# A change to a kernel

A Trainium2 kernel in raw Bass for eight cores. Each change is traced through the code before it is run; then its result is given, and at the end why.

## The inputs

From the reference program:

~~~python
kernel_name = 'mk_macaron_d1_jaxref_2048_2e7bca'
~~~

The reference program's inputs, by name, type and shape, before any split over the cores:

~~~text
L0_attn_u: float32 [4, 4096, 2048]
L0_attn_A_factors: float32 [8, 2, 2]
L0_attn_W_b_rank: float32 [2048, 64]
L0_attn_W_b_state: float32 [64, 256]
L0_attn_W_c_rank: float32 [256, 64]
L0_attn_W_c_model: float32 [64, 2048]
L0_attn_D_vec: float32 [2048]
L0_ffn_SU_ug: float32 [2048]
L0_ffn_SU_dp: float32 [8192]
L0_ffn_Wscale_ug: float32 [16384]
L0_ffn_Wscale_dp: float32 [2048]
L0_ffn_W_up: float32 [8192, 2048]
L0_ffn_W_gate: float32 [8192, 2048]
L0_ffn_W_down: float32 [2048, 8192]
~~~

## The kernel

This version passes the check below. Parts that the changes do not touch are left out, as marked.

~~~python
import contextlib
import numpy as np
import concourse.bass as bass
import concourse.mybir as mybir
from concourse.bass_utils import run_bass_kernel_spmd
F32 = mybir.dt.float32
BF16 = mybir.dt.bfloat16
AF = mybir.ActivationFunctionType
OP = mybir.AluOpType
D = 2048
TOK = 2048
NS = 4
SC = 512
NKT = 16
II = 8192
NIT = 64
PB = 256
# ... lines 18 to 24 stand in the diff
_NC_CACHE = {}
def _had(n):
    h = np.array([[1.0]], dtype=np.float32)
    while h.shape[0] < n:
        h = np.block([[h, h], [h, -h]])
    return np.ascontiguousarray(h.astype(np.float32))
class Prog:
# ... lines 32 to 36 left out
    def tok(self, sem):
        return (sem, self.cnt.get(id(sem), 0))
    def _waits(self, eng, toks):
        ws = []
        for t in toks:
            if t is None:
# ... lines 43 to 47 left out
            assert val <= self.cnt.get(id(sem), 0)
            key = (eng, id(sem))
            if val > self.seen.get(key, 0):
                self.seen[key] = val
                ws.append((sem, val))
        return ws
    def st(self, eng, fn, waits=(), inc=True):
        ws = self._waits(eng, waits)
        if not inc:
            self.steps[eng].append((fn, ws, None))
            return None
        sem = self.sem[eng]
        self.cnt[id(sem)] = self.cnt.get(id(sem), 0) + 1
        self.steps[eng].append((fn, ws, (sem, 1)))
        return self.tok(sem)
    def dma(self, eng, sem, out, in_, waits=()):
        ws = self._waits(eng, [self.tok(sem)] + list(waits))
        self.cnt[id(sem)] = self.cnt.get(id(sem), 0) + 16
        self.steps[eng].append(
            (lambda e, o=out, i=in_: e.dma_start(out=o, in_=i), ws, (sem, 16)))
        return self.tok(sem)
def build_nc():
    nc = bass.Bass("TRN2", target_bir_lowering=False)
    def din(name, shape):
        return nc.dram_tensor(name, shape, F32, kind="ExternalInput").ap()
    def scr(name, shape, dt):
        return nc.dram_tensor(name, shape, dt, kind="Internal").ap()
    uT = din("uT", [D, TOK])
    outT = nc.dram_tensor("outT", [D, TOK], F32, kind="ExternalOutput").ap()
    wug = din("wug", [NIT, 128, 2 * NKT * 128])
# ... lines 78 to 82 left out
    a2 = din("a2", [2, 16])
# ... lines 84 to 92 left out
    x1s = scr("x1s", [D, TOK], F32)
    x2s = scr("x2s", [D, TOK], F32)
    tsc = scr("tsc", [2, NS, 128, NKT, SC], BF16)
    gsc = scr("gsc", [2, NS, 128, NIT, SC], BF16)
    fsc = scr("fsc", [4, 64, 128, 512], BF16)
    dsc = scr("dsc", [8, 128, NIT, 256], BF16)
    stack = contextlib.ExitStack()
    with stack:
        def SB(name, shape, dtype):
# ... lines 102 to 120 stand in the diff
        H128B = SB("H128B", [128, 128], BF16)
        HKB = SB("HKB", [128, 128], BF16)
        ONES = SB("ONES", [128, 128], BF16)
        WSCU = SB("WSCU", [128, 64], F32)
        WSCG = SB("WSCG", [128, 64], F32)
        SUDP = SB("SUDP", [128, 64], F32)
        WSC05 = SB("WSC05", [128, 16], F32)
        DCOL = SB("DCOL", [128, 16], F32)
        SUC = SB("SUC", [128, 16], F32)
        EPSB = SB("EPSB", [128, 2], F32)
        PS = [stack.enter_context(nc.psum_tensor(f"P{i}", [128, 512], F32))
              for i in range(8)]
# ... lines 133 to 143 stand in the diff
        sPT = [SEM(f"sPT{i}") for i in range(2)]
        sP2 = [SEM(f"sP2{i}") for i in range(2)]
        sFL = [SEM(f"sFL{i}") for i in range(2)]
        sFL2 = [SEM(f"sFM{i}") for i in range(2)]
        sFS = [SEM(f"sFS{i}") for i in range(4)]
        sC = [SEM(f"sC{i}") for i in range(12)]
        block = stack.enter_context(nc.Block())
        ps_free = [[] for _ in range(8)]
        uTr = uT.rearrange("(k p) t -> p k t", p=128)
        x1r = x1s.rearrange("(k p) t -> p k t", p=128)
        x2r = x2s.rearrange("(k p) t -> p k t", p=128)
        def item(pos, n=1):
            return R[:, pos * 4096:(pos + n) * 4096]
# ... lines 157 to 161 left out
        t_suc = p.dma("scalar", sC[0], SUC[:, :], sucols)
        t_h128 = p.dma("gpsimd", sC[1], H128B[:, :], h128)
        t_hk = p.dma("gpsimd", sC[2], HKB[:, :], hk)
        t_wscu = p.dma("scalar", sC[3], WSCU[:, :], wscu_d)
        t_wscg = p.dma("scalar", sC[4], WSCG[:, :], wscg_d)
        t_sudp = p.dma("scalar", sC[5], SUDP[:, :], sudp_d)
        t_wsdp = p.dma("scalar", sC[6], WSC05[:, :], wscdp_d)
        t_dcol = p.dma("scalar", sC[7], DCOL[:, :], dcol_d)
        loads = []
        ring = {"next": 0}
# ... lines 172 to 209 stand in the diff
            bg.append([g, now[0]])
        def tick(us):
            now[0] += us
            for b in list(bg):
                if b[1] <= now[0]:
                    d = next(b[0], "end")
                    if d == "end":
                        bg.remove(b)
                    else:
                        b[1] = now[0] + (d or 0.0)
        def drain():
            while bg:
                tick(1000.0)
        def mm_group(bank, cols, pairs, waits, part=128):
            n = len(pairs)
            tok = None
            for k, (l, r) in enumerate(pairs):
                tok = p.st("tensor", lambda e, l=l, r=r, k=k: e.matmul(
                    PS[bank][0:part, cols[0]:cols[1]], l, r,
                    start=(k == 0), stop=(k == n - 1)),
                    waits if k == 0 else (), inc=(k == n - 1))
            return tok
        class Set:
            def __init__(self, x, xc, xa, rs, i, banks):
                self.X, self.XC, self.A, self.RS, self.i = x, xc, xa, rs, i
                self.b0, self.b1 = banks
# ... lines 236 to 257 stand in the diff
            c, b = (1.0, 0) if mix else (2048.0, 1)
            t = p.st("scalar", lambda e: e.activation(
                S.RS, PS[S.b0][:, PB:2 * PB], AF.Sqrt, bias=EPSB[:, b:b + 1], scale=c),
                [t_v, t_eps, S.rs_free])
            ps_free[S.b0] = [t, t_xc]
            t = p.st("vector", lambda e: e.reciprocal(S.RS, S.RS), [t])
            yield 3.0
            return t_xc, t_v, t
        def transform(S, f, blk, t_xc, t_v, t_rs):
            XC, A = S.XC, S.A
            t_ev = None
            for g in range(8):
                b = S.b1
                c0 = g * 2 * PB
                t = None
                for k in range(2):
                    kt = 2 * g + k
                    t = p.st("tensor", lambda e, b=b, k=k, kt=kt: e.matmul(
                        PS[b][:, k * PB:(k + 1) * PB], HP[:, kt * 128:(kt + 1) * 128],
                        XC[:, kt * PB:(kt + 1) * PB], start=True, stop=True),
                        [t_xc, t_hp, ps_free[b]] if k == 0 else (), inc=(k == 1))
                t_ev = p.st("vector", lambda e, b=b, c0=c0: e.tensor_tensor(
                    A[:, c0:c0 + 2 * PB].rearrange("p (k t) -> p k t", k=2),
                    PS[b][:, :].rearrange("p (k t) -> p k t", k=2),
                    bc(S.RS, 2), OP.mult), [t, t_v, t_rs])
                ps_free[b] = [t_ev]
                t_pe = t
                yield
            S.rs_free = [t_ev]
            src, dst = A, XC
            tl = [t_ev, t_pe]
            for dc in (8, 4, 2, 1):
                sv = src.rearrange("p (n h w) -> p n h w", h=2, w=dc * PB)
# ... lines 291 to 296 stand in the diff
                src, dst = dst, src
                yield
            S.xc_free = [t2]
            s, h = blk // 2, blk % 2
            t = p.dma("sync", sPT[S.i], tsc[f][s][:, :, h * PB:(h + 1) * PB], k3(A), [t2])
            S.a_free = [t]
            t_tok[f][s].append(t)
        def prep_first(S, blk):
            t_x = p.dma("sync", sPX[S.i], k3(S.X), uTr[:, :, blk * PB:(blk + 1) * PB],
                        [S.x_free])
            yield 25.0
            t_xc, t_v, t_rs = yield from norm(S, t_x, False)
            S.x_free = [t_xc]
            yield from transform(S, 0, blk, t_xc, t_v, t_rs)
        def prep_mixed(S, blk):
            s = blk // 2
            X, XC, A = S.X, S.XC, S.A
            t_x = p.dma("sync", sPX[S.i], k3(X), x1r[:, :, blk * PB:(blk + 1) * PB],
# ... lines 315 to 325 stand in the diff
            S.a_free = [t]
            yield 3.0
            SP = SPAD[:, S.i * PB:(S.i + 1) * PB]
            t_sp = p.st("scalar", lambda e: e.copy(SP[0:64, :], PS[S.b1][0:64, 0:PB]),
                        [t, t_zero, spad_free[S.i]])
            ps_free[S.b1] = [t_sp]
            t_d = None
            for kt in range(NKT):
                t_d = p.st("vector", lambda e, kt=kt: e.scalar_tensor_tensor(
                    X[:, kt * PB:(kt + 1) * PB], A[:, kt * PB:(kt + 1) * PB],
                    DCOL[:, kt:kt + 1], X[:, kt * PB:(kt + 1) * PB],
                    OP.mult, OP.add), [t_xn, t_dcol] if kt == 0 else ())
                if kt % 4 == 3:
                    yield
            S.a_free = [t, t_d]
            t_x2 = None
            for g in range(8):
                b = S.b1
                c0 = g * 2 * PB
                for k in range(2):
                    kt = 2 * g + k
# ... lines 347 to 353 stand in the diff
                ps_free[b] = [t_x2]
                yield
            spad_free[S.i] = t
            t_st = p.dma("sync", sP2[S.i], x2r[:, :, blk * PB:(blk + 1) * PB], k3(X),
                         [t_x2])
            x2_tok[s].append(t_st)
            yield 3.0
            t_xc, t_v, t_rs = yield from norm(S, t_x2, False)
            S.x_free = [t_xc, t_st]
            yield from transform(S, 1, blk, t_xc, t_v, t_rs)
        spad_free = [None, None]
        t_tok = [[[] for _ in range(NS)] for _ in range(2)]
# ... lines 366 to 382 stand in the diff
            ltok = [None] * len(units)
            def load(n):
                k, db, g = units[n]
                j = n % 2
                if k == 1:
                    ltok[n] = p.dma(
                        "gpsimd", sFL[j], fin[j].rearrange("p (c d) -> p c d", c=8),
                        wdr[:, g * 8:(g + 1) * 8, db * 512:(db + 1) * 512],
                        [in_free[j]])
                else:
                    v = fsc[db].rearrange("c q d -> (c q d)").rearrange(
                        "(q t d) -> q t d", q=128, t=64)
                    ltok[n] = p.dma(
                        "sync", sFL2[j], fin[j].rearrange("p (t d) -> p t d", t=8),
                        v[:, g * 8:(g + 1) * 8, :], [in_free[j], st1[db]])
            load(0)
            yield 15.0
            for n, (k, db, g) in enumerate(units):
# ... lines 401 to 405 left out
                for i in range(8):
                    b = 4 + i % 2
                    t = p.st("tensor", lambda e, b=b, i=i, j=j, mat=mat: e.matmul(
                        PS[b][:, :], mat[:, :], fin[j][:, i * 512:(i + 1) * 512],
                        start=True, stop=True),
                        [ltok[n], t_mat, ps_free[b]])
                    t_ev = p.st("scalar", lambda e, b=b, i=i, j=j: e.copy(
                        fou[j][:, i * 512:(i + 1) * 512], PS[b][:, :]),
                        [t, out_tok[j]])
                    ps_free[b] = [t_ev]
                    yield 1.5
                in_free[j] = [t]
                if k == 1:
                    out_tok[j] = [p.dma(
                        "sync", sFS[2 * j],
                        fsc[db][g * 8:(g + 1) * 8].rearrange("c p d -> p c d"),
                        fou[j].rearrange("p (c d) -> p c d", c=8), [t_ev])]
                    st1[db].append(out_tok[j][0])
                else:
                    ov = fou[j].rearrange("p (t e d) -> p e t d", t=8, e=2)
                    out_tok[j] = []
                    for h in range(2):
                        out_tok[j].append(p.dma(
                            "sync", sFS[2 * j + h],
# ... lines 430 to 452 stand in the diff
                          wcr.rearrange("(r p) c -> p r c", p=128))
            yield 15.0
            t_m = None
            c1_free = []
            for l in range(8):
                pt = PM[:, l * 256:(l + 1) * 256]
# ... lines 459 to 482 stand in the diff
                        PS[6][:, h * 64:(h + 1) * 64],
# ... lines 484 to 516 stand in the diff
            pos = seq["n"] % NITEM
            seq["n"] += n
# ... lines 519 to 595 stand in the diff
                if i >= len(units):
                    return
                s, dp = units[i]
                for h in range(2):
                    k = (2 * i + h) % 4
                    d0 = (2 * dp + h) * 128
# ... lines 602 to 608 stand in the diff
                    before(s)
                    for j in range(2 if s + 1 < NS else 0):
                        gpos[s + 1].append(g_load(f, s + 1, j))
                if i + 1 < len(units):
                    x_load(i + 1)
                u = unit["n"]
                unit["n"] = u + 1
                bk = [2 * (u % 2), 2 * (u % 2) + 1]
                tok = None
                for q in range(4):
                    n = nload["n"]
                    nload["n"] = n + 1
                    slot = n % NRING
                    W = RING[:, slot * 4096:(slot + 1) * 4096]
                    for tl in range(16):
                        t = q * 16 + tl
                        gp, t_G = gpos[s][t // 8]
                        c1 = gp * 4096 + (t % 8) * SC
                        for h in range(2):
                            c0 = tl * 256 + h * 128
                            tok = p.st("tensor", lambda e, b=bk[h], c0=c0, W=W, c1=c1, t=t:
                                       e.matmul(PS[b][:, :], W[:, c0:c0 + 128],
                                                R[:, c1:c1 + SC],
                                                start=(t == 0), stop=(t == NIT - 1)),
                                       [ring_tok[n], t_G,
                                        ps_free[bk[h]] if t == 0 else None],
                                       inc=(h == 1 and tl % 8 == 7))
                        if tl % 8 == 7 and dp == 7:
                            item_free[gp] = [tok]
                            if s + 1 < NS and t < 48:
# ... lines 639 to 645 stand in the diff
                    k = (2 * i + h) % 4
                    dt = 2 * dp + h
                    xs = XS[:, k * SC:(k + 1) * SC]
                    t_x = p.st("vector", lambda e, b=bk[h], xs=xs, dt=dt:
                               e.scalar_tensor_tensor(
                                   xs, PS[b][:, :], WSC05[:, dt:dt + 1], xs,
                                   OP.mult, OP.add), [tok, xload[(f, i, h)], t_vec])
                    ps_free[bk[h]] = [t_x]
                    tk = p.dma("sync", sXS[k], xout[dt * 128:(dt + 1) * 128,
# ... lines 655 to 662 stand in the diff
        t_hp = None
        for k in range(NKT):
            t_hp = p.st("vector", lambda e, k=k: e.tensor_scalar(
                HP[:, k * 128:(k + 1) * 128], H128B[:, :], SUC[:, k:k + 1], None,
                OP.mult), [t_suc, t_h128] if k == 0 else ())
        t_v1 = p.st("vector", lambda e: e.tensor_tensor(
            WSCU[:, :], WSCU[:, :], SUDP[:, :], OP.mult), [t_wscu, t_sudp])
        t_v1 = p.st("vector", lambda e: e.tensor_single_scalar(
# ... lines 671 to 711 stand in the diff
            def mk(nm):
                def body(eng):
                    for fn, ws, inc in p.steps[nm]:
                        for sem, val in ws:
                            eng.wait_ge(sem, val)
                        if fn is not None:
                            ins = fn(eng)
                            if inc is not None:
                                ins.then_inc(inc[0], inc[1])
# ... lines 721 to 724 left out
def _prep_host(inputs):
# ... lines 726 to 730 left out
    wug = np.empty((64, 128, 2, 16, 128), f32)
    wug[:, :, 0] = wu.transpose(1, 3, 2, 0)
    wug[:, :, 1] = wg.transpose(1, 3, 2, 0)
    wug = wug.reshape(64, 128, 4096)
# ... lines 735 to 744 left out
    A = np.asarray(inputs["L0_attn_A_factors"], f32)
    a2 = np.ascontiguousarray(A.transpose(1, 0, 2).reshape(2, 16))
# ... lines 747 to 783 left out
~~~

## The check

Each version is built for the chip and then run in the instruction-level simulator with its race detector on. The run must end, and the outputs must be finite and agree with the reference within bounds. A version can fail by a data race, a semaphore race, a deadlock, NaN or inf, wrong values, a read of memory that it has not written, or a refusal by the build. The simulator fills memory that was never written with NaN and refuses most reads of bytes that still belong to an earlier tile.

## Change 1, to the kernel above

~~~diff
--- before.py
+++ after.py
@@ -18,7 +18,8 @@
 NBLK = TOK // PB
 NRING = 4
 NITEM = 10
-FIRST = (0, 16, 24, 30)
+NSLAB = 3
+FIRST = (20, 32)
 MM = 0.216
 C8192 = 1.0 / float(np.sqrt(8192.0))
 EPS = 1e-5
@@ -102,19 +103,21 @@
             return stack.enter_context(nc.sbuf_tensor(name, shape, dtype))
         def SEM(name):
             return stack.enter_context(nc.semaphore(name))
-        R = SB("R", [128, NITEM * 4096], BF16)
-        RING = SB("RING", [128, NRING * 4096], BF16)
+        BIG = SB("BIG", [128, 79872], BF16)
+        RING = BIG[:, 0:NRING * 4096]
+        R = BIG[:, NRING * 4096:57344]
+        SL = BIG[:, 57344:69632]
+        SUMS = BIG[:, 69632:75776]
+        XS = BIG[:, 75776:79872].bitcast(F32)
+        WT = [XS[:, 0:512], XS[:, 512:1024]]
+        YT = XS[:, 1024:1536]
+        SIL = BIG[:, 75776 + 3072:79872]
         PXF = SB("PXF", [128, NKT * PB], F32)
         PXC = SB("PXC", [128, NKT * PB], BF16)
         PXA = SB("PXA", [128, NKT * PB], BF16)
-        QXF = SB("QXF", [128, NKT * PB], F32)
-        QXC = SB("QXC", [128, NKT * PB], BF16)
-        QXA = SB("QXA", [128, NKT * PB], BF16)
         PRS = SB("PRS", [128, 2 * PB], F32)
         SPAD = SB("SPAD", [128, 2 * PB], BF16)
-        GST = SB("GST", [128, 6 * SC], BF16)
-        SIL = SB("SIL", [128, 2 * SC], BF16)
-        XS = SB("XS", [128, 4 * SC], F32)
+        GST = SB("GST", [128, 4 * SC], BF16)
         HP = SB("HP", [128, NKT * 128], BF16)
         GP = SB("GP", [128, D], BF16)
         WBRB = SB("WBRB", [128, NKT * 64], BF16)
@@ -133,11 +136,11 @@
         p = Prog()
         p.sem = {"scalar": SEM("eS"), "vector": SEM("eV"), "gpsimd": SEM("eG"),
                  "tensor": SEM("ePE")}
-        sRU = [SEM(f"sRU{i}") for i in range(NRING)]
+        sRU = [SEM(f"sRU{i}") for i in range(NSLAB)]
         sRD = [SEM(f"sRD{i}") for i in range(NRING)]
-        sG = [SEM(f"sG{i}") for i in range(6)]
+        sG = [SEM(f"sG{i}") for i in range(4)]
         sGL = [SEM(f"sGL{i}") for i in range(NITEM)]
-        sTL = [SEM(f"sTL{i}") for i in range(NS)]
+        sTL = [[SEM(f"sTL{c}{i}") for i in range(4)] for c in range(2)]
         sXL = [SEM(f"sXL{i}") for i in range(4)]
         sXS = [SEM(f"sXS{i}") for i in range(4)]
         sPX = [SEM(f"sPX{i}") for i in range(2)]
@@ -172,38 +175,23 @@
         ring_tok = []
         ring_free = [None] * NRING
         dn_tok = [[] for _ in range(8)]
-        def ring_emit():
+        def ring_emit(limit):
             n = ring["next"]
-            if n >= len(loads):
+            if n >= limit:
                 return
-            while loads[n][0] == "D" and not fold_done[0]:
+            while not fold_done[0]:
                 tick(2.0)
             ring["next"] = n + 1
             slot = n % NRING
-            dst = RING[:, slot * 4096:(slot + 1) * 4096]
-            kind, a, b = loads[n]
-            if kind == "U":
-                ring_tok.append(p.dma("gpsimd", sRU[slot], dst, wug[a],
-                                      [ring_free[slot]]))
-            else:
-                ring_tok.append(p.dma(
-                    "sync", sRD[slot], dst.rearrange("p (t d) -> p t d", t=16),
-                    dsc[a][:, b * 16:(b + 1) * 16, :],
-                    [ring_free[slot], dn_tok[a]]))
-        def ring_done(n, tok):
-            ring_free[n % NRING] = tok
-            ring_emit()
-        u_order = []
-        for t in range(NIT):
-            u_order.append((t, [s for s in range(NS) if t >= FIRST[s]]))
-        for t in range(FIRST[NS - 1]):
-            u_order.append((t, [s for s in range(NS) if t < FIRST[s]]))
-        u_last = [max(i for i, (t, ps) in enumerate(u_order) if s in ps)
-                  for s in range(NS)]
+            a, b = loads[n]
+            ring_tok.append(p.dma(
+                "sync", sRD[slot],
+                RING[:, slot * 4096:(slot + 1) * 4096].rearrange("p (t d) -> p t d", t=16),
+                dsc[a][:, b * 16:(b + 1) * 16, :], [ring_free[slot], dn_tok[a]]))
         d_order = [(s, dp, q) for s in range(NS) for dp in range(8) for q in range(4)]
+        DN = len(d_order)
         for _ in range(2):
-            loads += [("U", t, None) for t, _ in u_order]
-            loads += [("D", dp, q) for _, dp, q in d_order]
+            loads += [(dp, q) for _, dp, q in d_order]
         bg = []
         now = [0.0]
         def put(g):
@@ -236,22 +224,31 @@
                 self.x_free, self.xc_free, self.a_free, self.rs_free = [], [], [], []
         def k3(ap):
             return ap.rearrange("p (k t) -> p k t", k=NKT)
+        def kh(ap):
+            return ap.rearrange("p (k t) -> p k t", k=8)
+        def hf(ap, h):
+            return ap[:, h * 8 * PB:(h + 1) * 8 * PB]
         def bc(ap, n):
             return ap.unsqueeze(1).to_broadcast([128, n, PB])
         def norm(S, t_x, mix):
             X, XC, A = S.X, S.XC, S.A
-            t = p.st("scalar", lambda e: e.copy(A, X), [t_x, S.a_free])
-            yield 5.5
+            for h in range(2):
+                t = p.st("scalar", lambda e, h=h: e.copy(hf(A, h), hf(X, h)),
+                         [t_x, S.a_free])
+                yield 3.0
             t = mm_group(S.b0, (0, PB), [(ONES[:, :], A[:, k * PB:(k + 1) * PB])
                                       for k in range(NKT)],
                          [t, t_ones, ps_free[S.b0]])
             yield 3.0
-            t_xc = p.st("vector", lambda e: e.tensor_tensor(
-                k3(XC), k3(X), bc(PS[S.b0][:, 0:PB], NKT), OP.subtract),
-                [t, t_x, S.xc_free])
-            yield 6.5
-            t = p.st("scalar", lambda e: e.activation(A, XC, AF.Square), [t_xc, t])
-            yield 5.5
+            t_mm = t
+            for h in range(2):
+                t_xc = p.st("vector", lambda e, h=h: e.tensor_tensor(
+                    kh(hf(XC, h)), kh(hf(X, h)), bc(PS[S.b0][:, 0:PB], 8), OP.subtract),
+                    [t_mm, t_x, S.xc_free])
+                yield 4.0
+                t = p.st("scalar", lambda e, h=h: e.activation(
+                    hf(A, h), hf(XC, h), AF.Square), [t_xc, t_mm])
+                yield 3.0
             t_v = mm_group(S.b0, (PB, 2 * PB), [(ONES[:, :], A[:, k * PB:(k + 1) * PB])
                                              for k in range(NKT)], [t])
             yield 3.0
@@ -291,6 +288,7 @@
                 dv = dst.rearrange("p (n h w) -> p n h w", h=2, w=dc * PB)
                 t1 = p.st("vector", lambda e, sv=sv, dv=dv: e.tensor_tensor(
                     dv[:, :, 0, :], sv[:, :, 0, :], sv[:, :, 1, :], OP.add), tl)
+                yield
                 t2 = p.st("vector", lambda e, sv=sv, dv=dv: e.tensor_tensor(
                     dv[:, :, 1, :], sv[:, :, 0, :], sv[:, :, 1, :], OP.subtract))
                 tl = [t2]
@@ -315,11 +313,12 @@
                         [S.x_free, x1_tok[s]])
             yield 25.0
             t_xc, t_v, t_rs = yield from norm(S, t_x, True)
-            t_xn = p.st("vector", lambda e: e.tensor_tensor(
-                k3(A), k3(XC), bc(S.RS, NKT), OP.mult), [t_v, t_rs])
+            for h in range(2):
+                t_xn = p.st("vector", lambda e, h=h: e.tensor_tensor(
+                    kh(hf(A, h)), kh(hf(XC, h)), bc(S.RS, 8), OP.mult), [t_v, t_rs])
+                yield 3.5
             S.rs_free = [t_xn]
             S.xc_free = [t_xn]
-            yield 6.5
             t = mm_group(S.b1, (0, PB), [(WBRB[:, k * 64:(k + 1) * 64],
                                        A[:, k * PB:(k + 1) * PB]) for k in range(NKT)],
                          [t_xn, t_wbrb, ps_free[S.b1]], part=64)
@@ -347,7 +346,7 @@
                     t = p.st("tensor", lambda e, b=b, k=k, kt=kt: e.matmul(
                         PS[b][:, k * PB:(k + 1) * PB], GP[:, kt * 128:(kt + 1) * 128],
                         SP, start=True, stop=True),
-                        [t_sp, t_gp, ps_free[b]] if k == 0 else (), inc=(k == 1))
+                        [t_sp, gp_tok[0], ps_free[b]] if k == 0 else (), inc=(k == 1))
                 t_x2 = p.st("vector", lambda e, b=b, c0=c0: e.tensor_tensor(
                     X[:, c0:c0 + 2 * PB], X[:, c0:c0 + 2 * PB], PS[b][:, :], OP.add),
                     [t, t_d])
@@ -366,17 +365,20 @@
         x1_tok = [[] for _ in range(NS)]
         x2_tok = [[] for _ in range(NS)]
         S0 = Set(PXF[:, :], PXC[:, :], PXA[:, :], PRS[:, 0:PB], 0, (6, 7))
-        S1 = Set(QXF[:, :], QXC[:, :], QXA[:, :], PRS[:, PB:2 * PB], 1, (5, 4))
+        S1 = Set(BIG[:, 28672:36864].bitcast(F32), BIG[:, 36864:40960],
+                 BIG[:, 40960:45056], PRS[:, PB:2 * PB], 1, (5, 4))
+        S2 = Set(BIG[:, 57344:65536].bitcast(F32), BIG[:, 65536:69632],
+                 BIG[:, 69632:73728], PRS[:, PB:2 * PB], 1, (5, 4))
         def in_turn(gens):
             for g in gens:
                 yield from g
         def fold():
             wdr = wdn.rearrange("(c p) d -> p c d", p=128)
-            qx = QXF[:, :].bitcast(BF16)
+            qx = PXF[:, :].bitcast(BF16)
             fin = [qx[:, 0:4096], qx[:, 4096:8192]]
-            fou = [QXC[:, :], QXA[:, :]]
-            in_free = [list(S1.x_free), list(S1.x_free)]
-            out_tok = [list(S1.xc_free), list(S1.a_free)]
+            fou = [PXC[:, :], PXA[:, :]]
+            in_free = [list(S0.x_free), list(S0.x_free)]
+            out_tok = [list(S0.xc_free), list(S0.a_free)]
             st1 = [[] for _ in range(4)]
             units = [(1, db, g) for db in range(4) for g in range(8)]
             units += [(2, db, g) for db in range(4) for g in range(8)]
@@ -430,23 +432,24 @@
                             dsc[2 * db + h][:, g * 8:(g + 1) * 8, :], ov[:, h, :, :],
                             [t_ev]))
                         dn_tok[2 * db + h].append(out_tok[j][h])
-            S1.x_free = in_free[0] + in_free[1]
-            S1.xc_free, S1.a_free = list(out_tok[0]), list(out_tok[1])
+            S0.x_free = in_free[0] + in_free[1]
+            S0.xc_free, S0.a_free = list(out_tok[0]), list(out_tok[1])
             fold_done[0] = True
         fold_done = [False]
         def mixer_consts():
             PM = PXF[0:2, 0:2048]
             WCM = PXF[0:64, 2048:4096]
-            C1 = XS[0:2, 512:768]
-            ATC = XS[0:2, 768:784]
-            WBS = XS[:, 1024:1152]
-            WCR = XS[:, 1152:1280]
-            T1C = XS[:, 1280:1408]
-            KTC = XS[0:64, 1408:1472]
-            MC = XS[:, 1536:2048]
+            FC = PXC[:, :].bitcast(F32)
+            C1 = FC[0:2, 512:768]
+            ATC = FC[0:2, 768:784]
+            WBS = FC[:, 1024:1152]
+            WCR = FC[:, 1152:1280]
+            T1C = FC[:, 1280:1408]
+            KTC = FC[0:64, 1408:1472]
+            MC = FC[:, 1536:2048]
             t_pm = p.dma("sync", sPX[0], PM, pmat, [S0.x_free])
             t_wcm = p.dma("sync", sC[11], WCM, wcm, [S0.x_free])
-            t_at = p.dma("sync", sC[8], ATC, a2)
+            t_at = p.dma("sync", sC[8], ATC, a2, [S0.xc_free])
             t_wbs = p.dma("sync", sC[9], WBS.rearrange("p (r c) -> p r c", r=2),
                           wbsT.rearrange("(r p) c -> p r c", p=128))
             t_wcr = p.dma("sync", sC[10], WCR.rearrange("p (r c) -> p r c", r=2),
@@ -459,24 +462,24 @@
                 t = p.st("tensor", lambda e, l=l, pt=pt: e.matmul(
                     PS[6][0:2, 0:256], ATC[:, 2 * l:2 * l + 2], pt,
                     start=True, stop=True), [t_pm, t_at, ps_free[6]])
-                yield 3.0
+                yield 2.0
                 t = p.st("vector", lambda e: e.tensor_copy(C1, PS[6][0:2, 0:256]),
                          [t, c1_free])
                 ps_free[6] = [t]
-                yield 3.0
+                yield 2.0
                 for h in range(2):
                     t_c = p.st("tensor", lambda e, h=h, pt=pt: e.matmul(
                         PS[7][:, h * 256:(h + 1) * 256], C1[:, h * 128:(h + 1) * 128],
                         pt, start=True, stop=True), [t, ps_free[7]], inc=(h == 1))
                 c1_free = [t_c]
-                yield 3.0
+                yield 2.0
                 if l == 0:
                     t_m = p.st("vector", lambda e: e.tensor_copy(MC, PS[7][:, :]), [t_c])
                 else:
                     t_m = p.st("vector", lambda e: e.tensor_tensor(
                         MC, MC, PS[7][:, :], OP.mult), [t_c, t_m])
                 ps_free[7] = [t_m]
-                yield 3.0
+                yield 2.0
             for h in range(2):
                 for r in range(2):
                     t = p.st("tensor", lambda e, h=h, r=r: e.matmul(
@@ -484,33 +487,33 @@
                         MC[:, r * 256 + h * 128:r * 256 + (h + 1) * 128],
                         WBS[:, r * 64:(r + 1) * 64], start=(r == 0), stop=(r == 1)),
                         [t_m, t_wbs, ps_free[6]], inc=(h == 1 and r == 1))
-            yield 3.0
+            yield 2.0
             t = p.st("vector", lambda e: e.tensor_copy(T1C, PS[6][:, 0:128]), [t])
             ps_free[6] = [t]
-            yield 3.0
+            yield 2.0
             for r in range(2):
                 t_k = p.st("tensor", lambda e, r=r: e.matmul(
                     PS[7][0:64, 0:64], WCR[:, r * 64:(r + 1) * 64],
                     T1C[:, r * 64:(r + 1) * 64], start=(r == 0), stop=(r == 1)),
                     [t, t_wcr, ps_free[7]], inc=(r == 1))
-            yield 3.0
+            yield 2.0
             t_kt = p.st("vector", lambda e: e.tensor_copy(KTC, PS[7][0:64, 0:64]), [t_k])
             ps_free[7] = [t_kt]
-            yield 3.0
+            yield 2.0
             for q in range(4):
                 W = WCM[:, q * 512:(q + 1) * 512]
                 t = p.st("tensor", lambda e, W=W: e.matmul(
                     PS[6][0:64, :], KTC, W, start=True, stop=True),
                     [t_wcm, t_kt, ps_free[6]])
-                yield 4.0
+                yield 2.0
                 gp_tok[0] = p.st("vector", lambda e, q=q: e.tensor_copy(
                     GP[0:64, q * 512:(q + 1) * 512], PS[6][0:64, :]), [t, t_zero])
                 ps_free[6] = [gp_tok[0]]
                 yield
+            gp_tok.append(True)
             S0.x_free = [t, t_c]
-            xs_free[0] = [t, t_k, t_c]
+            S0.xc_free = [t, t_k, t_c]
         gp_tok = [None]
-        xs_free = [[]]
         item_free = [[] for _ in range(NITEM)]
         seq = {"n": 0}
         def take(n):
@@ -519,77 +522,197 @@
             return pos
         unit = {"n": 0}
         nload = {"n": 0}
-        sil_free = [None, None]
-        gst_tok = [None] * 6
+        gst_tok = [None] * 4
         g_store = {}
         xload = {}
-        def t_load(f, s):
-            pos = take(2)
-            tok = p.dma("sync", sTL[s],
-                        item(pos, 2).rearrange("p (k t) -> p k t", k=NKT),
-                        tsc[f][s], [item_free[pos], item_free[pos + 1], t_tok[f][s]])
-            return pos, tok
+        tmp = {"w": [None, None], "y": None, "s1": None, "s2": None, "n": 0, "xs": []}
+        t7_free = [[], []]
+        sl_free = [[] for _ in range(NSLAB)]
+        sum_free = [[], []]
+        def t7(c, j):
+            c0 = (7 * c + j) * 4096
+            return BIG[:, c0:c0 + 4096]
+        def t7_build(f, c, toks):
+            tk = {}
+            for i, (j, s, h) in enumerate(((1, 0, 0), (4, 1, 1), (5, 1, 0), (6, 0, 1))):
+                tk[j] = p.dma("sync", sTL[c][i], kh8(t7(c, j)),
+                              tsc[f][2 * c + s][:, 8 * h:8 * h + 8, :],
+                              [t7_free[c], t_tok[f][2 * c + s]])
+            yield 20.0
+            for o, a, b, op in ((0, 1, 4, OP.add), (2, 5, 4, OP.subtract),
+                                (3, 6, 1, OP.subtract), (5, 5, 1, OP.add),
+                                (6, 6, 4, OP.add)):
+                for h in range(2):
+                    tk[o] = p.st("vector", lambda e, o=o, a=a, b=b, op=op, h=h:
+                                 e.tensor_tensor(
+                                     t7(c, o)[:, h * 2048:(h + 1) * 2048],
+                                     t7(c, a)[:, h * 2048:(h + 1) * 2048],
+                                     t7(c, b)[:, h * 2048:(h + 1) * 2048], op),
+                                 [tk[a], tk[b], t7_free[c]])
+                    yield
+            toks[c] = tk
+        def kh8(ap):
+            return ap.rearrange("p (k t) -> p k t", k=8)
+        def strassen(banks, n, a, b, wa, wb, us, done):
+            A, C, B, Dk = banks
+            i = tmp["n"]
+            tmp["n"] = i + 1
+            W, Y = WT[i % 2], YT
+            tok = {}
+            def prod(j, bank, acc, more):
+                for k in range(n):
+                    tok[j] = p.st("tensor", lambda e, k=k: e.matmul(
+                        PS[bank][:, :], a(j, k), b(j, k),
+                        start=(k == 0 and not acc), stop=(k == n - 1),
+                        skip_group_check=True),
+                        ([ps_free[bank] if not acc else None, wa(j), wb(j)] + more)
+                        if k == 0 else (), inc=(k == n - 1))
+                tick(us)
+            def add(o, x, y, op, waits):
+                return p.st("vector", lambda e: e.tensor_tensor(o, x, y, op), waits)
+            prod(1, A, False, [])
+            prod(3, C, False, [])
+            t_s3 = p.st("scalar", lambda e: e.copy(W, PS[C][:, :]),
+                        [tok[3], tmp["w"][i % 2], tmp["xs"]])
+            prod(4, B, False, [])
+            t_w = add(W, PS[B][:, :], W, OP.add, [tok[4], t_s3])
+            t_s1 = add(Y, PS[A][:, :], W, OP.add, [tok[1], t_w, tmp["y"], tmp["xs"]])
+            prod(6, Dk, False, [])
+            t_y = add(Y, PS[Dk][:, :], Y, OP.add, [tok[6], t_s1])
+            ps_free[Dk] = [t_y]
+            prod(5, C, True, [t_s3])
+            t_z = add(W, W, PS[C][:, :], OP.subtract, [tok[5], t_s1])
+            ps_free[C] = [t_z]
+            done("12", tok[5], C)
+            prod(2, B, True, [t_w])
+            t_22 = add(Y, Y, PS[B][:, :], OP.subtract, [tok[2], t_y])
+            ps_free[B] = [t_22]
+            done("21", tok[2], B)
+            done("22", t_22, Y)
+            prod(7, A, True, [t_s1])
+            t_11 = add(W, PS[A][:, :], W, OP.add, [tok[7], t_z])
+            ps_free[A] = [t_11]
+            done("11", t_11, W)
+            tmp["w"][i % 2] = [t_11]
+            return [Dk, B, C, A], tok[7]
         def g_load(f, s, j):
             pos = take(1)
             toks = [g_store[(f, s, t)] for t in range(8 * j, 8 * j + 8)]
             tok = p.dma("sync", sGL[pos], item(pos).rearrange("p (t c) -> p t c", t=8),
                         gsc[f][s][:, 8 * j:8 * j + 8, :], [item_free[pos]] + toks)
             return pos, tok
-        def u_phase(f, tpos, gpos):
-            for i, (t, parts) in enumerate(u_order):
-                n = nload["n"]
-                nload["n"] = n + 1
-                while ring["next"] <= n:
-                    ring_emit()
-                slot = n % NRING
-                W = RING[:, slot * 4096:(slot + 1) * 4096]
-                for s in parts:
-                    if tpos[s] is None:
-                        while len(t_tok[f][s]) < 2:
-                            tick(5.0)
-                        tpos[s] = t_load(f, s)
-                    pos, t_T = tpos[s]
-                    T = item(pos, 2)
-                    u = unit["n"]
-                    unit["n"] = u + 1
-                    bu, bgt = 2 * (u % 2) + 1, 2 * (u % 2)
-                    tt = {}
-                    for which, b in ((1, bgt), (0, bu)):
-                        for k in range(NKT):
-                            c0 = which * 2048 + k * 128
-                            tok = p.st("tensor", lambda e, b=b, c0=c0, k=k, W=W, T=T: e.matmul(
-                                PS[b][:, :], W[:, c0:c0 + 128], T[:, k * SC:(k + 1) * SC],
-                                start=(k == 0), stop=(k == NKT - 1)),
-                                [ring_tok[n], t_T, ps_free[b]] if k == 0 else (),
-                                inc=(k == NKT - 1))
-                            if k % 8 == 7:
-                                tick(8 * MM)
-                        tt[which] = tok
-                    sl = u % 2
-                    ssl = SIL[:, sl * SC:(sl + 1) * SC]
-                    t_sil = p.st("scalar", lambda e, b=bgt, ssl=ssl, t=t: e.activation(
-                        ssl, PS[b][:, :], AF.Silu, scale=WSCG[:, t:t + 1]),
-                        [tt[1], sil_free[sl], t_wscg])
-                    ps_free[bgt] = [t_sil]
-                    gs = u % 6
-                    gsl = GST[:, gs * SC:(gs + 1) * SC]
-                    t_g = p.st("vector", lambda e, b=bu, ssl=ssl, gsl=gsl, t=t:
-                               e.scalar_tensor_tensor(
-                                   gsl, PS[b][:, :], WSCU[:, t:t + 1], ssl,
-                                   OP.mult, OP.mult),
-                               [tt[0], t_sil, t_vec, gst_tok[gs]])
-                    ps_free[bu] = [t_g]
-                    sil_free[sl] = t_g
-                    gst_tok[gs] = p.dma("sync", sG[gs], gsc[f][s][:, t, :], gsl, [t_g])
-                    g_store[(f, s, t)] = gst_tok[gs]
-                    if i == u_last[s]:
-                        item_free[pos] = [tok]
-                        item_free[pos + 1] = [tok]
-                        for _ in range(2 if s < 3 else 0):
-                            gpos[0].append(g_load(f, 0, len(gpos[0])))
-                    elif t >= 44 and s == 0 and len(gpos[0]) < 2:
-                        gpos[0].append(g_load(f, 0, len(gpos[0])))
-                ring_done(n, tok)
+        def u_phase(f, t7_tok, need, gpos):
+            order = [(t, [0] if t < FIRST[f] else [0, 1]) for t in range(NIT)]
+            order += [(t, [1]) for t in range(FIRST[f])]
+            last = [max(i for i, (t, cs) in enumerate(order) if c in cs) for c in range(2)]
+            sl_tok = [None] * len(order)
+            sm_tok = [None] * len(order)
+            def slab(i):
+                k = i % NSLAB
+                return SL[:, k * 4096:(k + 1) * 4096]
+            def load(i):
+                if i < len(order):
+                    sl_tok[i] = p.dma("gpsimd", sRU[i % NSLAB], slab(i),
+                                      wug[order[i][0]], [sl_free[i % NSLAB]])
+            def sums(i):
+                if i >= len(order):
+                    return
+                L = slab(i)
+                U = SUMS[:, (i % 2) * 3072:(i % 2) * 3072 + 3072]
+                q = [L[:, x * 1024:(x + 1) * 1024] for x in range(4)]
+                u = [U[:, x * 1024:(x + 1) * 1024] for x in range(3)]
+                tk = {3: sl_tok[i], 4: sl_tok[i]}
+                for j, o, x, y, op in ((1, u[0], q[0], q[3], OP.add),
+                                       (2, u[1], q[2], q[3], OP.add),
+                                       (6, q[2], q[2], q[0], OP.subtract),
+                                       (5, u[2], q[0], q[1], OP.add),
+                                       (7, q[1], q[1], q[3], OP.subtract)):
+                    tk[j] = p.st("vector", lambda e, o=o, x=x, y=y, op=op: e.tensor_tensor(
+                        o, x, y, op),
+                        [sl_tok[i], sum_free[i % 2], tk.get(2) if j == 6 else None,
+                         tk.get(5) if j == 7 else None])
+                    sm_tok[i] = (tk, {1: u[0], 2: u[1], 5: u[2], 3: q[0], 4: q[3],
+                                      6: q[2], 7: q[1]})
+                    yield
+            for i in range(3):
+                load(i)
+            for _ in sums(0):
+                pass
+            banks = [0, 1, 2, 3]
+            slot7 = {1: 0, 2: 1, 3: 2, 4: 3, 5: 4, 6: 5, 7: 6}
+            for i, (t, cs) in enumerate(order):
+                tk, wp = sm_tok[i]
+                for c in cs:
+                    if t7_tok[c] is None:
+                        need(c)
+                    if c == cs[-1]:
+                        put(sums(i + 1))
+                    n = unit["n"]
+                    unit["n"] = n + 1
+                    g1 = GST[:, (2 * n % 4) * SC:(2 * n % 4 + 1) * SC]
+                    g2 = GST[:, (2 * n % 4 + 1) * SC:(2 * n % 4 + 2) * SC]
+                    si = [SIL[:, 0:SC], SIL[:, SC:2 * SC]]
+                    cb = {}
+                    def mul(src, sl, g, x, key, slot):
+                        tg = p.st("vector", lambda e: e.scalar_tensor_tensor(
+                            g, src, WSCU[:, t:t + 1], sl, OP.mult, OP.mult),
+                            x + [t_vec, gst_tok[slot]])
+                        tmp[key] = tg
+                        return tg
+                    def done(name, tok, where):
+                        if name == "12":
+                            cb["12"] = (tok, where)
+                        elif name == "21":
+                            cb["s1"] = p.st("scalar", lambda e: e.activation(
+                                si[0], PS[where][:, :], AF.Silu, scale=WSCG[:, t:t + 1]),
+                                [tok, tmp["s1"], t_wscg])
+                            ps_free[where].append(cb["s1"])
+                        elif name == "22":
+                            ts = p.st("scalar", lambda e: e.activation(
+                                si[1], where, AF.Silu, scale=WSCG[:, t:t + 1]),
+                                [tok, tmp["s2"], t_wscg])
+                            tmp["y"] = [ts]
+                            tc, C = cb["12"]
+                            cb["g2"] = mul(PS[C][:, :], si[1], g2, [tc, ts], "s2",
+                                           2 * n % 4 + 1)
+                            ps_free[C].append(cb["g2"])
+                        else:
+                            cb["g1"] = mul(where, si[0], g1, [tok, cb["s1"]], "s1",
+                                           2 * n % 4)
+                    banks, tok = strassen(
+                        banks, 8,
+                        lambda j, k: wp[j][:, k * 128:(k + 1) * 128],
+                        lambda j, k: t7(c, slot7[j])[:, k * SC:(k + 1) * SC],
+                        lambda j: tk[j], lambda j: t7_tok[c][slot7[j]], 8 * MM, done)
+                    tmp["w"][(tmp["n"] - 1) % 2] = [cb["g1"]]
+                    for h, key, g in ((0, "g1", g1), (1, "g2", g2)):
+                        sl = 2 * n % 4 + h
+                        gst_tok[sl] = p.dma("sync", sG[sl], gsc[f][2 * c + h][:, t, :], g,
+                                            [cb[key]])
+                        g_store[(f, 2 * c + h, t)] = gst_tok[sl]
+                    if i == last[c]:
+                        t7_free[c] = [tok]
+                        if c == 0:
+                            for r in range(NRING):
+                                ring_free[r] = [tok]
+                                ring_emit(f * DN + r + 1)
+                            for pos in range(3):
+                                item_free[pos] = [tok]
+                                gpos[0].append(g_load(f, 0, pos))
+                        else:
+                            for pos in range(3, NITEM):
+                                item_free[pos] = [tok]
+                                if pos < 8:
+                                    gpos[0].append(g_load(f, 0, pos))
+                sl_free[i % NSLAB] = [tok]
+                sum_free[i % 2] = [tok]
+                while i + 1 < len(order) and (sm_tok[i + 1] is None
+                                              or len(sm_tok[i + 1][0]) < 7):
+                    tick(2.0)
+                load(i + 3)
+            tmp["xs"] = []
+            x_first[0] = [tmp["s1"], tmp["s2"]]
+        x_first = [[]]
         def d_phase(f, xin, xin_tok, xout, out_tok, gpos, before, ahead):
             units = [(s, dp) for s in range(NS) for dp in range(8)]
             def x_load(i):
@@ -602,7 +725,7 @@
                     xload[(f, i, h)] = p.dma(
                         "sync", sXL[k], XS[:, k * SC:(k + 1) * SC],
                         xin[d0:d0 + 128, s * SC:(s + 1) * SC],
-                        [p.tok(sXS[k]), xs_free[0], xin_tok[s]])
+                        [p.tok(sXS[k]), x_first[0], xin_tok[s]])
             x_load(0)
             for i, (s, dp) in enumerate(units):
                 if dp == 0:
@@ -639,7 +762,8 @@
                                 gpos[s + 1].append(g_load(f, s + 1, 2 + t // 8))
                         if tl % 4 == 3:
                             tick(8 * MM)
-                    ring_done(n, tok)
+                    ring_free[slot] = tok
+                    ring_emit((f + 1) * DN)
                     if s == NS - 1:
                         ahead(dp, q)
                 for h in range(2):
@@ -655,8 +779,6 @@
                                                     s * SC:(s + 1) * SC], xs, [t_x])
                     if out_tok is not None:
                         out_tok[s].append(tk)
-        for _ in range(4):
-            ring_emit()
         first = [prep_first(S0 if b % 2 == 0 else S1, b) for b in range(NBLK)]
         next(first[0])
         next(first[1])
@@ -671,41 +793,62 @@
             WSCU[:, :], WSCU[:, :], C8192, OP.mult), [t_v1])
         t_vec = p.st("vector", lambda e: e.tensor_single_scalar(
             WSC05[:, :], WSC05[:, :], 0.5, OP.mult), [t_wsdp])
-        put(first[0])
-        put(first[1])
+        put(in_turn([first[0], first[2]]))
+        put(in_turn([first[1], first[3]]))
         drain()
         t_wbrb = p.dma("gpsimd", sC[1], WBRB[:, :], wbr)
         def side0():
-            yield from in_turn([first[b] for b in (2, 4, 6)])
-            yield from mixer_consts()
-        def side1():
-            yield from in_turn([first[b] for b in (3, 5, 7)])
+            yield from in_turn([first[4], first[6]])
             yield from fold()
         put(side0())
-        put(side1())
-        tpos = [None] * NS
+        put(in_turn([first[5], first[7]]))
+        toks = [None, None]
+        for _ in t7_build(0, 0, toks):
+            pass
+        def need(f, c, S):
+            while len(t_tok[f][2 * c]) < 2 or len(t_tok[f][2 * c + 1]) < 2:
+                tick(2.0)
+            t7_free[c] += S.x_free + S.xc_free + S.a_free if S else []
+            put(t7_build(f, c, toks))
+            while toks[c] is None:
+                tick(2.0)
         gpos = [[] for _ in range(NS)]
-        u_phase(0, tpos, gpos)
-        t_gp = gp_tok[0]
-        tpos = [None] * NS
+        u_phase(0, toks, lambda c: need(0, c, S1), gpos)
+        sl = [x for k in sl_free + sum_free for x in k]
+        S2.x_free, S2.xc_free, S2.a_free = list(sl), list(sl), list(sl)
+        S2.rs_free = list(S1.rs_free)
         def mix_part(s):
             def late(g):
                 yield 10.0
                 yield from g
-            put(late(prep_mixed(S0, 2 * s)))
-            put(late(prep_mixed(S1, 2 * s + 1)))
+            if s < 3:
+                put(late(prep_mixed(S0, 2 * s)))
+                put(late(prep_mixed(S2, 2 * s + 1)))
+            else:
+                put(late(in_turn([prep_mixed(S0, 2 * s), prep_mixed(S0, 2 * s + 1)])))
         def before(s):
-            if s >= 1:
+            if s == 0:
+                put(mixer_consts())
+            else:
+                while len(gp_tok) < 2:
+                    tick(2.0)
                 mix_part(s - 1)
-        def ahead(dp, q):
-            for s in range(3):
-                if tpos[s] is None and len(t_tok[1][s]) == 2 and (
-                        s < 1 or (dp == 7 and q >= s)) and (s == 0 or tpos[s - 1]):
-                    tpos[s] = t_load(1, s)
-        d_phase(0, uT, [[] for _ in range(NS)], x1s, x1_tok, gpos, before, ahead)
+        d_phase(0, uT, [[] for _ in range(NS)], x1s, x1_tok, gpos, before,
+                lambda dp, q: None)
+        drain()
         mix_part(NS - 1)
+        for k in range(NSLAB):
+            sl_free[k] = S2.x_free + S2.xc_free
+        sum_free = [list(S2.a_free), list(S2.a_free)]
+        tmp["xs"] = [p.tok(x) for x in sXS]
+        t7_free[0] = list(ring_free) + item_free[0] + item_free[1] + item_free[2]
+        t7_free[1] = [x for i in item_free[3:] for x in i]
+        toks = [None, None]
+        seq["n"] = 0
+        for _ in t7_build(1, 0, toks):
+            pass
         gpos = [[] for _ in range(NS)]
-        u_phase(1, tpos, gpos)
+        u_phase(1, toks, lambda c: need(1, c, None), gpos)
         d_phase(1, x2s, x2_tok, outT, None, gpos, lambda s: None, lambda dp, q: None)
         p.st("sync", None, [p.tok(x) for x in sXS], inc=False)
         for name in p.steps:
~~~

### Trace

1. The hunks in order.
- Constants: `NSLAB = 3`, `FIRST = (20, 32)`.
- SBUF: `BIG` [128, 79872] bf16 now holds RING, R, SL, SUMS, XS (aliased by `WT`, `YT`, `SIL`), S1 and S2. The QX tensors go and GST shrinks to 4 slots.
- Semaphores: `sRU` 3, `sG` 4, `sTL` 2x4.
- Ring: only the down-projection loads remain, with a `limit`.
- `norm`, `transform` and `prep_mixed` are split into halves or given extra yields. GP's token is read from `gp_tok[0]` late.
- `fold` moves to PXF/PXC/PXA. `mixer_consts` uses `FC` in PXC instead of XS.
- `t7_build`, `strassen` (banks 0-3) and a new `u_phase` replace the plain up-projection.
- `d_phase` uses `x_first`. The driver adds `need`, `drain` and S2.

2. Space. BIG is 159744 bytes per partition. PXF 16384, PXC and PXA 16384, PRS 2048, SPAD 1024, GST 4096, HP 4096, GP 4096 and WBRB 2048 bring it to 209920. The small constants add 768 + 768 + 192 + 8, giving 211656. The Trainium skill's SBUF page leaves about 208 KiB = 212992. The old set (R 81920, RING 32768, two sets of 32768, and so on) also sums to 211656. It fits.

3. Overlays. `t7(c, j)` starts at (7c+j)*4096. For c=0 it covers 0..28672, which is ring slots 0-3 and items 0-2. For c=1 it covers 28672..57344, which is items 3-9. S1 lies at 28672..45056, inside t7(1, 0..3). S2 lies at 57344..73728, over the slabs and SUMS. The `need` line adds `S.x_free + S.xc_free + S.a_free` before t7(1, ...) is built, so the writer side is ordered.

4. Does `fold`, now after first[6], meet first[7] on banks 4 and 5? `norm` holds bank 5 across yields without updating `ps_free`. `put(side0())` and `put(in_turn([first[5], first[7]]))` are entered with the same `now`, and both yield the same delays, so first[6] and first[7] end in the same tick. `fold` then issues a load and yields 15.0 before its first matmul. There is no overlap.

5. Halved norm. The second Square waits `[t_xc, t_mm]`, and `t_v` waits for the last scalar token. The new `yield` between t1 and t2 leaves t1's wait ahead of t2 on the vector queue. Nothing is lost here.

6. Strassen algebra. The slab quarters are q0=U1, q1=U2, q2=G1, q3=G2. The sums give U1+G2, G1+G2, G1-U1, U1+U2 and U2-G2. The T side gives B11+B22, B11, B12-B22, B21-B11, B22, B11+B12 and B21+B22. These are the seven products, and the in-place sums come after their last plain use. Bank A takes M1 then M7, C takes M3 then M5, B takes M4 then M2, and D takes M6. Accumulating onto M1, M3 and M4 uses `start=False` with bits still set, which is the intended continuation.

7. When is each operand evaluated? `Prog.st` only does `self.steps[eng].append((fn, ws, ...))`. The call happens at the end, in `body`: `ins = fn(eng)`, after both `u_phase` calls have returned. Any name not bound by default or by a finished call's own parameter therefore has its last value.
In `prod`, `lambda e, k=k: e.matmul(PS[bank][:, :], a(j, k), b(j, k), ...)` binds `bank`, `j` and `acc` safely, since each `prod` call has its own frame. But `a` and `b` are the functions passed by `u_phase`: `lambda j, k: wp[j][:, k * 128:(k + 1) * 128]` and `lambda j, k: t7(c, slot7[j])[...]`. Their `wp` and `c` are loop variables of `u_phase`, and they are read only when `fn(eng)` runs.

8. Does anything force them earlier? `wa(j)` and `wb(j)` are called at trace time, so the waits use the right iteration. `a(j, k)` and `b(j, k)` stand inside the deferred lambda. The removed code bound `W=W, T=T` as defaults; the new code binds nothing of the kind.

9. Values for f=0. `order` has 64+20 = 84 entries, and the last is i=83, t=19, cs=[1]. So every one of the phase's matmuls reads `wp` of i=83 and c=1. That is slab 83%3=2 (BIG 65536..69632), SUMS half 83%2=1 (72704..75776), and t7(1, ...) (28672..57344).
- First trip, i=0, c=0, M1: the waits cover sums(0) in SUMS half 0 and t7(0, 0). The bytes read are SUMS half 1, first written by sums(1), and t7(1, 0), which is the low half of S1.X.
- Middle trip, i=30, c=0: correct would be slab 0 and SUMS half 0. It again reads slab 2 and half 1.
- Last trip, i=83: it alone uses the right weights.

10. Ordering at the first trip. first[5] is put before `u_phase`. Its `p.dma("sync", sPX[1], k3(S.X), uTr...)` writes BIG 28672..36864 after waiting for S1.x_free, long satisfied. M1 of unit 0 waits for nothing of that DMA (`sPX[1]`), and the DMA waits for nothing of M1. Likewise sums(1) writes SUMS half 1 with `sum_free[1]` empty, while unit 0's tensor reads of that half carry only tokens for half 0. Both are unordered read/write pairs on every schedule.

11. The same late binding hits `WSCU[:, t:t + 1]` in `mul` and `WSCG[:, t:t + 1]` in `done`: every scale becomes column 19. That is wrong values with no race. SUMS half 1 has no earlier writer when M1 of unit 0 reads it, so NaN would also enter there.

12. Remaining places. `take` gives 0..2 and then 3..7, matching the `pos` values. The ring emits 4+124 = 128 loads per phase. prep_mixed needs about 100 ticks against 128 per `s`. x_load waits for `x_first`, the last vector readers of W and SIL. `mixer_consts` reaches PXC only after `S0.xc_free`. None of these adds a fault.

13. Weighing. The late-bound `wp` and `c` are certain and strike the first Strassen product. They give unordered accesses to S1.X and SUMS half 1, with NaN from unwritten SUMS as the close rival and wrong scales behind both. The forecast is a data race reported first.

Verdict before the run: it fails with a data race (chance of passing: 3 in 100).

### Result

The version read memory that it had not written, or went out of bounds.

~~~text
RuntimeError: Attempt to read data for sbuf tensor BIG (id: 6) accessed memory that's uninitialized
~~~

## Trying a fix

Steps 7 to 9 and 11 found it. BIG in the message holds SUMS half 1, columns 72704 to 75776, which unit 0 reads through the late `wp` of i=83 before any write. Binding `wp`, `c` and both scale indices `t` where each lambda is made cures it.

~~~diff
--- before.py
+++ after.py
@@ -655,5 +655,5 @@
                     cb = {}
                     def mul(src, sl, g, x, key, slot):
-                        tg = p.st("vector", lambda e: e.scalar_tensor_tensor(
+                        tg = p.st("vector", lambda e, t=t: e.scalar_tensor_tensor(
                             g, src, WSCU[:, t:t + 1], sl, OP.mult, OP.mult),
                             x + [t_vec, gst_tok[slot]])
@@ -664,10 +664,10 @@
                             cb["12"] = (tok, where)
                         elif name == "21":
-                            cb["s1"] = p.st("scalar", lambda e: e.activation(
+                            cb["s1"] = p.st("scalar", lambda e, t=t: e.activation(
                                 si[0], PS[where][:, :], AF.Silu, scale=WSCG[:, t:t + 1]),
                                 [tok, tmp["s1"], t_wscg])
                             ps_free[where].append(cb["s1"])
                         elif name == "22":
-                            ts = p.st("scalar", lambda e: e.activation(
+                            ts = p.st("scalar", lambda e, t=t: e.activation(
                                 si[1], where, AF.Silu, scale=WSCG[:, t:t + 1]),
                                 [tok, tmp["s2"], t_wscg])
@@ -682,6 +682,6 @@
                     banks, tok = strassen(
                         banks, 8,
-                        lambda j, k: wp[j][:, k * 128:(k + 1) * 128],
-                        lambda j, k: t7(c, slot7[j])[:, k * SC:(k + 1) * SC],
+                        lambda j, k, wp=wp: wp[j][:, k * 128:(k + 1) * 128],
+                        lambda j, k, c=c: t7(c, slot7[j])[:, k * SC:(k + 1) * SC],
                         lambda j: tk[j], lambda j: t7_tok[c][slot7[j]], 8 * MM, done)
                     tmp["w"][(tmp["n"] - 1) % 2] = [cb["g1"]]
~~~

Each matmul now reads the slab, sums and T tiles whose tokens it waits for, and each scale takes its own column. The seven products, the in-place sums and the handovers between overlays of BIG recount correctly, and no buffer or wait is added. What remains is a fault that the early stop hid: an overlay race late in the second phase, or bf16 rounding of the Strassen sums beyond the bounds. Both look less likely than a pass. Chance of passing: 84 in 100.

The patched version failed with a data race.

~~~text
PsumBankConflict: PSUM bank conflict (core 0): DVE READ(P2) and the earlier Activation READ(P2) both use PSUM bank 2, partitions 0-31, and nothing orders them: the earlier instruction is Activation instruction #28 and engine DVE is only synchronized with Activation instructions through #27. Two engines may not access one 2048-byte PSUM bank within the same 32-partition quadrant at the same time, reads included and whether or not their bytes overlap (here partitions 0-127 on Activation and 0-127 on DVE): the bank is one single-ported RAM per partition and the hardware does not arbitrate. On trn2 the NEFF runs to completion and NRT reports TRAINIUM_NC_ERROR_TYPE_PSUM_COLLISION (NRT_EXEC_COMPLETED_WITH_ERR, code 1004), a colliding read can return corrupted data and a colliding Activation or DVE write is mostly dropped; measured for every pairing of a PE write, an Activation read or write and a DVE read or write in one block, clean across quadrants and across banks. Order the two with a semaphore wait, or put them on different banks. (neuron-cc's scheduler fences such pairs, in a pass co
~~~

### A second try, on top of the first

The first try's cause held and the unwritten read is gone; a fault it hid now shows. The message, cut at its end, says DVE and Activation both read P2 with nothing ordering them. Unit 0 takes banks 0, 1, 2, 3 as A, C, B, Dk, so P2 is B. After product 2, `t_22` has vector read `PS[B]`, while `done("21", tok[2], B)` has scalar run Silu on the same bank. Both wait only for `tok[2]`. The change's `strassen` brought this in; no bytes race, but one bank takes one engine at a time. The Silu must wait for `t_22`, which already waits for `tok[2]`. Scalar's other read, `t_s3` in C, is fenced by product 5. The waits in `norm`, `fold` and `prep_mixed` keep their banks apart.

~~~diff
--- before.py
+++ after.py
@@ -588,5 +588,5 @@
             t_22 = add(Y, Y, PS[B][:, :], OP.subtract, [tok[2], t_y])
             ps_free[B] = [t_22]
-            done("21", tok[2], B)
+            done("21", t_22, B)
             done("22", t_22, Y)
             prod(7, A, True, [t_s1])
~~~

Scalar now starts its Silu on bank B only after vector has finished `t_22`, and the next product there waits for both through `ps_free[B]`. The token is emitted before the wait, so no cycle arises. Banks A and Dk are read by vector alone and C's scalar read precedes product 5. The first run stopped in unit 0, so a later overlay race or the rounding of the bf16 sums remains the risk; a pass is still more likely. Chance of passing: 85 in 100.

The patched version passed the check.

The run confirms both repairs together, in the simulator only, since the patched version was not run on a chip. The patch cures both faults. It gives up only the freedom to start the "21" Silu before `t_22` has read bank B. The `t=t` defaults were not tested alone. The first message names only BIG, so the columns of SUMS half 1 are inferred from the code. In the second try "Both wait only for `tok[2]`" is false: `t_22` also waits for `t_y`, and the Silu for `tmp["s1"]` and `t_wscg`.

## Why change 1 failed

Two rules decide the case. The first comes from the code: a stored lambda has to bind, while it is traced, every operand name that a later trip gives another value, because `ins = fn(eng)` runs after both `u_phase` calls. Before the change the defaults `W=W, T=T` and `t=t` did so.

The second is the rule of the Trainium skill's PSUM page: two engines may not access one bank in the same quadrant at once, even when both only read. Before the change the Silu read `bgt` and vector read `bu`, two different banks, so the two readers never met.

A chip would be harmed by both faults: by the code it would multiply by the wrong slab, sums or token block in most products, and by the skill's page colliding reads can return wrong data.

The trace in hindsight. Steps 7 to 9 reach the first cause and the right bytes. Step 9's "it alone uses the right weights" is false, though: slabs repeat every 3 trips and SUMS halves every 2, so each trip with i%6 = 5 (5, 11, ..., 83) has its weights at those same addresses.

Step 13 went wrong, with "The forecast is a data race reported first" and NaN as the "close rival". Step 11 had "SUMS half 1 has no earlier writer when M1 of unit 0 reads it" but filed it as NaN. The check lists "a read of memory that it has not written" on its own. That read needs only M1 itself, while the SUMS race also needs the later `sums(1)`. The S1.X race of step 10 was real in the failing version but unreported.

Step 11's "every scale becomes column 19" fits phase 0 only; in phase 1 the last t is 31.

Step 6 assigned the banks but never compared their readers, and so missed the collision in bank B that the first try's run reported. The patched version has neither this nor the late binding of steps 7 to 11.

To carry over. Where instructions are stored as lambdas and built after tracing, check every captured name, including those inside helper closures passed as arguments, for its value at build time. If the late value points at a buffer whose first writer comes later, expect a never-written read before a race. For each PSUM bank, list the engines that read it as well as those that write it, and find the wait that orders any two accesses by different engines in one quadrant.
